# A change to a kernel

A Trainium2 kernel in raw Bass. Each change is traced through the code before it is run; then its result is given, and at the end why.

## The inputs

From the reference program:

~~~python
kernel_name = 'mk_xattn_seq_d4_seqx_r8_687a22'
~~~

The reference program's inputs, by name, type and shape:

~~~text
x: float32 [4, 256, 256]
ctx_2048: float32 [4, 64, 256]
mask_BxS2_ik0: int32 [4, 64]
mask_BxS2_bf1: bool [4, 64]
L0_xattn_q_w: float32 [256, 256]
L0_xattn_q_b: float32 [256]
L0_xattn_kv_w: float32 [256, 512]
L0_xattn_kv_b: float32 [512]
L0_xattn_out_w: float32 [256, 256]
L0_xattn_out_b: float32 [256]
L0_xattn_postnorm_w: float32 [256]
L0_xattn_mlp_w1: float32 [256, 1024]
L0_xattn_mlp_b1: float32 [1024]
L0_xattn_mlp_w2: float32 [1024, 256]
L0_xattn_mlp_b2: float32 [256]
L1_xattn_ln1_scale: float32 [256]
L1_xattn_ln1_offset: float32 [256]
L1_xattn_wq1: float32 [256, 2048]
L1_xattn_bq1: float32 [2048]
L1_xattn_wk1: float32 [256, 2048]
L1_xattn_bk1: float32 [2048]
L1_xattn_wv1: float32 [256, 2048]
L1_xattn_bv1: float32 [2048]
L1_xattn_wo1: float32 [2048, 256]
L1_xattn_bo1: float32 [256]
L1_xattn_bias_k1: float32 [1, 1, 16, 128]
L1_xattn_bias_v1: float32 [1, 1, 16, 128]
L1_xattn_ln2_scale: float32 [256]
L1_xattn_ln2_offset: float32 [256]
L1_xattn_wq2: float32 [256, 2048]
L1_xattn_bq2: float32 [2048]
L1_xattn_wk2: float32 [256, 2048]
L1_xattn_bk2: float32 [2048]
L1_xattn_wv2: float32 [256, 2048]
L1_xattn_bv2: float32 [2048]
L1_xattn_wo2: float32 [2048, 256]
L1_xattn_bo2: float32 [256]
L1_xattn_bias_k2: float32 [1, 1, 16, 128]
L1_xattn_bias_v2: float32 [1, 1, 16, 128]
L1_xattn_ln_mlp_scale: float32 [256]
L1_xattn_ln_mlp_offset: float32 [256]
L1_xattn_w_fc1: float32 [256, 1024]
L1_xattn_b_fc1: float32 [1024]
L1_xattn_w_fc2: float32 [1024, 256]
L1_xattn_b_fc2: float32 [256]
L2_xattn_ln1_w: float32 [256]
L2_xattn_ln1_b: float32 [256]
L2_xattn_q_w: float32 [256, 256]
L2_xattn_q_b: float32 [256]
L2_xattn_k_w: float32 [256, 256]
L2_xattn_k_b: float32 [256]
L2_xattn_v_w: float32 [256, 256]
L2_xattn_v_b: float32 [256]
L2_xattn_cproj_w: float32 [256, 256]
L2_xattn_cproj_b: float32 [256]
L2_xattn_ln2_w: float32 [256]
L2_xattn_ln2_b: float32 [256]
L2_xattn_fc_w: float32 [256, 1024]
L2_xattn_fc_b: float32 [1024]
L2_xattn_proj_w: float32 [1024, 256]
L2_xattn_proj_b: float32 [256]
L3_xattn_ln1_scale: float32 [256]
L3_xattn_ln1_offset: float32 [256]
L3_xattn_wq1: float32 [256, 2048]
L3_xattn_bq1: float32 [2048]
L3_xattn_wk1: float32 [256, 2048]
L3_xattn_bk1: float32 [2048]
L3_xattn_wv1: float32 [256, 2048]
L3_xattn_bv1: float32 [2048]
L3_xattn_wo1: float32 [2048, 256]
L3_xattn_bo1: float32 [256]
L3_xattn_bias_k1: float32 [1, 1, 16, 128]
L3_xattn_bias_v1: float32 [1, 1, 16, 128]
L3_xattn_ln2_scale: float32 [256]
L3_xattn_ln2_offset: float32 [256]
L3_xattn_wq2: float32 [256, 2048]
L3_xattn_bq2: float32 [2048]
L3_xattn_wk2: float32 [256, 2048]
L3_xattn_bk2: float32 [2048]
L3_xattn_wv2: float32 [256, 2048]
L3_xattn_bv2: float32 [2048]
L3_xattn_wo2: float32 [2048, 256]
L3_xattn_bo2: float32 [256]
L3_xattn_bias_k2: float32 [1, 1, 16, 128]
L3_xattn_bias_v2: float32 [1, 1, 16, 128]
L3_xattn_ln_mlp_scale: float32 [256]
L3_xattn_ln_mlp_offset: float32 [256]
L3_xattn_w_fc1: float32 [256, 1024]
L3_xattn_b_fc1: float32 [1024]
L3_xattn_w_fc2: float32 [1024, 256]
L3_xattn_b_fc2: float32 [256]
~~~

## The kernel

This version passes the check below. Parts that the changes do not touch are left out, as marked.

~~~python
import numpy as np
from contextlib import ExitStack
import concourse.bass as bass
from concourse import mybir
F32 = mybir.dt.float32
F32R = mybir.dt.float32r
I32 = mybir.dt.int32
U8 = mybir.dt.uint8
ACT = mybir.ActivationFunctionType
ALU = mybir.AluOpType
AX = mybir.AxisListType
P = 128
D = 256
DH = D // P
B = 4
S = 256
C = 64
TOK = B * S
TILES = TOK // P
H = 16
# ... lines 21 to 26 left out
VO = HD + 1
# ... lines 28 to 33 left out
COLS = {}
def _col(name, n):
    COLS[name] = (sum(w for _, w in COLS.values()), n)
for _v in ("bk", "bv", "bias_k", "bias_v"):
    for _l, _i in ATTN:
        _col(f"{_l}_{_v}{_i}", H)
# ... lines 40 to 57 left out
NCOLS = sum(w for _, w in COLS.values())
# ... lines 59 to 75 left out
def build(nc, t):
    ctx = ExitStack()
    with ctx:
        def sb(name, shape, dt=F32):
            return ctx.enter_context(nc.sbuf_tensor(name, shape, dt))
        def sem(name):
            return ctx.enter_context(nc.semaphore(name))
        x = sb("x", [P, TILES, D])
        ctxT = sb("ctxT", [P, 2, DH, B * C])
        cols = sb("cols", [P, NCOLS])
        brow = sb("brow", [P, len(ROWS), D])
        ident = sb("ident", [P, P])
        ones = sb("ones", [P, P])
# ... lines 89 to 103 left out
        kinT = arena[:, 2048:4608].rearrange("p (d b n) -> p d b n", d=DH, b=B)
        w0 = arena[:, 4608:5632].rearrange("p (w d n) -> p w d n", w=2, d=DH)
# ... lines 106 to 130 left out
        Q0 = first_q[:, :].rearrange("p (m j e n) -> p m j e n", m=2, j=4, e=2)
# ... lines 132 to 155 left out
        def pT0(n):
            k = n % 8
            if k < 4:
                return early_slots[:, k, :]
            if k == 4:
                return arena[:, 1024:1024 + VT0 * P]
            at = 2 * 4 * KEYS0 + (k - 5) * VT0 * P
            return late_slots[:, at:at + VT0 * P]
        mx = sb("mx", [P, 2, H])
        mx2 = sb("mx2", [P, 2, H])
        sm = sb("sm", [P, 2, H])
        rinv = sb("rinv", [P, 2, H])
        nb = sb("nb", [P, 2, 2])
        qT2 = arena[:, 4096:5120].rearrange("p (k m n) -> p k m n", k=2, m=4)
        on = arena[:, 5120:5632].rearrange("p (k n) -> p k n", k=2)
        oT = sb("oT", [P, 2, DH, P])
        hid = arena[:, 0:4096].rearrange("p (k f n) -> p k f n", k=2, f=FT)
        hidL = arena_r[:, 0:4096].rearrange("p (k f n) -> p k f n", k=2, f=FT)
        hidH = arena_r[:, 5632:9728].rearrange("p (k f n) -> p k f n", k=2, f=FT)
        ps = ctx.enter_context(nc.psum_tensor("ps", [P, 8, 512], F32))
        spare_k = nc.dram_tensor("spare_k", (B, 2, 2, P, KEYS0), F32).ap()
        spare_q = nc.dram_tensor("spare_q", (B, 2, 2, P, S), F32).ap()
        in_vec = sem("in_vec")
        in_vw0 = sem("in_vw0")
# ... lines 180 to 185 stand in the diff
        in_l2 = sem("in_l2")
        in_ring = [sem(f"in_ring{i}") for i in range(RING)]
        stored = sem("stored")
        pool_set = sem("pool_set")
        consts_ready = sem("consts_ready")
        mask_ready = sem("mask_ready")
        kvd_ready = sem("kvd_ready")
        xb_ready = sem("xb_ready")
        proj_ps = sem("proj_ps")
        proj_act = sem("proj_act")
        proj_dve = sem("proj_dve")
        s0_ps = sem("s0_ps")
        nb_ready = sem("nb_ready")
        p0_ready = sem("p0_ready")
        hl_out = [sem(f"hl_out{i}") for i in range(2)]
        in_k0 = [sem(f"in_k0_{i}") for i in range(2)]
        in_q0 = [sem(f"in_q0_{i}") for i in range(2)]
        q0_set = sem("q0_set")
        row_set = sem("row_set")
        w0_scaled = sem("w0_scaled")
        base_ps = sem("base_ps")
        base_copied = sem("base_copied")
        hl_ready = sem("hl_ready")
        v0_ps = sem("v0_ps")
        v0_ready = sem("v0_ready")
        pv0_ps = sem("pv0_ps")
        o0_ready = sem("o0_ready")
        rinv0_ready = sem("rinv0_ready")
        w0_pool = sem("w0_pool")
        t0_ps = sem("t0_ps")
        pt0_ready = sem("pt0_ready")
        kv_ps = sem("kv_ps")
        k_ready = sem("k_ready")
        k_rest = sem("k_rest")
        v_ready = sem("v_ready")
        g_ready = sem("g_ready")
        u_ready = sem("u_ready")
        wq_ready = sem("wq_ready")
        vpart_ready = sem("vpart_ready")
        vacc_ready = sem("vacc_ready")
# ... lines 226 to 271 left out
        def col(name, i=0, n=1):
            at = COLS[name][0] + i
            return cols[:, at:at + n]
        PASSES = ((0, 0), (0, 1), (1, 0))
        HALF = H // 2 * C
        def up_slot(l, b, f):
            if b == 0 and l > 0:
                bank, half = (((2, 4, 5, 6) if l == 2 else (0, 1, 2, 5))[f // 2], f % 2)
            else:
                bank, half = f // 2, f % 2
            return ps[:, bank, half * 256:(half + 1) * 256]
        TURN_M = ((7, 7), (7, 7), (4, 2), (7, 7))
        SCORES = ((0, 1), (2, 5))
        def turn_bank(l, b):
            return TURN_M[l][b] if b < 2 else 4
        JOBS = [("kc", m) for m in range(4)] + [("vc", b) for b in range(B)]
        NJ = len(JOBS)
        def step0(n):
            return n // 16, 4 * (n // 8 % 2) + n % 4, n // 4 % 2
        def base0_out(t):
            bank = 7 - t if t < 4 else 7
            return ps[:, bank, 0:S] if t % 2 else ps[:, bank, 0:KEYS0]
        def v0_out(b, j):
            if j < 2:
                return ps[:, 7 if b else 3, 256 * j:256 * j + 256]
# ... lines 297 to 311 stand in the diff
                sp.dma_start(w1[:, :, :], t["w1"][l]).then_inc(in_w1, 16)
                sp.dma_start(w2[:, :, :], t["w2"][l]).then_inc(in_w2, 16)
            def load_keys(a):
                if a >= 2:
                    sp.wait_ge(wq_ready, (a - 1) * H)
                sp.dma_start(lnb[:, a % 2, :, 0:D], t["lnb"][a]).then_inc(in_ln, 16)
                for h in range(H):
                    n = a * H + h
                    if n >= RING:
                        sp.wait_ge(vw_ps, n - RING + 1)
                        sp.wait_ge(vpart_ready, n - RING + 1)
                    sp.dma_start(ring[:, n % RING, :], t["heads"][a, h]).then_inc(in_ring[n % RING], 16)
            def spread0(b, m):
                q = 2 * b + m
                for w, (spare, at) in enumerate(((spare_k, slice(0, KEYS0)), (spare_q, slice(KEYS0, KEYS0 + S)))):
                    sp.wait_ge(hl_ready, 2 * q + w + 1)
                    sp.dma_start(spare[b, m].rearrange("c p n -> p c n"), HL[:, m, :, at].bitcast(F32))\
                        .then_inc(hl_out[w], 16)
                if b >= 1:
                    sp.wait_ge(s0_ps, 16 * (b - 1) + 8 * m + 8)
                if q == 0:
                    sp.wait_ge(mask_ready, 1)
                    sp.wait_ge(row_set, 32)
                sp.dma_start(K0[96:97, m, :, 0:C].bitcast(F32),
                             mask0[96:97, b * C:(b + 1) * C].bitcast(F32).unsqueeze(1).broadcast_to([1, 4, C]))\
                    .then_inc(in_k0[m], 16)
                sp.wait_ge(hl_out[0], 16 * (q + 1))
# ... lines 339 to 351 stand in the diff
            sp.wait_ge(pool_set, 1)
# ... lines 353 to 359 stand in the diff
            sp.dma_start(x[:, :, :], t["x"]).then_inc(in_w0, 16)
            sp.dma_start(brow[:, :, :], t["brow"]).then_inc(in_w0, 16)
            load_mlp(0)
            for b in range(1, B):
                spread0(b, 0)
                spread0(b, 1)
            sp.wait_ge(s0_ps, TILES * PAIRS)
            load_keys(0)
            load_mlp(1)
            load_keys(1)
            sp.wait_ge(vw_ps, 2 * H)
            sp.wait_ge(vpart_ready, 2 * H)
            sp.dma_start(wp2, t["wp2"]).then_inc(in_l2, 16)
            sp.dma_start(vw2, t["vw2"]).then_inc(in_l2, 16)
            sp.wait_ge(rows_done, rows_before("M1"))
            sp.dma_start(ctxD, t["ctxD"]).then_inc(in_l2, 16)
            load_mlp(2)
            sp.wait_ge(rows_done, rows_before("M2"))
            load_keys(2)
            load_mlp(3)
            load_keys(3)
            for b in range(B):
                sp.wait_ge(rows_done, rows_before("M3") + b + 1)
                sp.dma_start(t["out"][b], x[:, 2 * b:2 * b + 2, :]).then_inc(stored, 16)
            sp.wait_ge(stored, 16 * B)
        @block.gpsimd
        def _(pool):
            g = nc.gpsimd
            g.memset(ones[:, :], 1.0).then_inc(pool_set, 1)
            g.memset(V0, 0.0).then_inc(pool_set, 1)
            g.memset(ident[:, :], 0.0).then_inc(pool_set, 1)
            g.memset(e16q[:, :], 0.0).then_inc(pool_set, 1)
            pool.wait_ge(pool_set, 4)
            g.affine_select(out=ident[:, :], in_=ident[:, :], compare_op=ALU.not_equal, fill=1.0,
                            base=0, pattern=[[-1, P]], channel_multiplier=1).then_inc(pool_set, 1)
            g.memset(e16q[:, :].rearrange("p (q r) -> p q r", q=4)[:, :, HD:HD + 1], 1.0).then_inc(pool_set, 1)
            g.memset(lnb[:, :, 1, D:D + 1], 1.0).then_inc(pool_set, 1)
            pool.wait_ge(pool_set, 7)
# ... lines 398 to 422 left out
            def split_weights(l, j):
                c, high = j // 2, j % 2 == 0
                part = slice(c % 2 * 512, c % 2 * 512 + 512)
                two = slice(2 * (c - 4), 2 * (c - 4) + 2)
                w = w1[:, c // 2, part] if c < 4 else w2[:, two, :]
                wH = w1H[:, c // 2, part] if c < 4 else w2H[:, two, :]
                wL = w1L[:, c // 2, part] if c < 4 else w2L[:, two, :]
# ... lines 430 to 443 left out
            for n in range(TILES * PAIRS):
                pool.wait_ge(rinv0_ready, n + 1)
                w = prob0[:, n % 4, :].rearrange("p (e c) -> p e c", e=2)
                g.tensor_tensor(w, w, rinv[:, n % 2, 0:2].unsqueeze(2).broadcast_to([P, 2, KEYS0]), ALU.mult)\
# ... lines 448 to 459 left out
            def tokens(a):
                for n in range(TILES):
# ... lines 462 to 470 left out
                    g.tensor_tensor(pm, pm, rinv[:, k, 0:H // 2].unsqueeze(2).broadcast_to([P, H // 2, C]), ALU.mult)\
# ... lines 472 to 535 left out
        @block.tensor
        def _(pe):
            mm = nc.tensor.matmul
            def project():
                for n, (kind, i) in enumerate(JOBS):
# ... lines 541 to 543 left out
                    if kind == "kc":
                        for d in range(DH):
                            mm(o[:, 0:B * C], wp2[:, d, 512 + i * P:512 + (i + 1) * P], ctxT[:, 0, d, :],
                               start=(d == 0), stop=False)
                        mm(o[:, 0:B * C], e16q[:, :], mask2[:, :], start=False, stop=True).then_inc(proj_ps, 1)
                    else:
                        for d in range(DH):
                            m = mm(o[:, 0:D], ctxD[:, d, i, :], vw2[:, 0, d, :], start=(d == 0), stop=(d == 1))
                        m.then_inc(proj_ps, 1)
            def turn_m(l, b):
# ... lines 554 to 557 left out
                for d in range(DH):
                    for u in range(2):
                        at = d * 256 + u * P
                        last = nc.tensor.transpose(ps[:, turn_bank(l, b), at:at + P],
                                                   z[:, k, u, d * P:(d + 1) * P], ident[:, :])
                last.then_inc(zmT_ps, 1)
            def up(l, b, fs):
# ... lines 565 to 569 left out
                for f in fs:
                    if b >= 1 and f % 2 == 0:
                        pe.wait_ge(hid_ready, (n - 1) * FT + f + 2)
                    block = slice(f * P, (f + 1) * P)
                    o = up_slot(l, b, f)
                    for d in range(DH):
                        mm(o, w1H[:, d, block], hH[:, k, d, :], start=(d == 0), stop=False)
                        mm(o, w1H[:, d, block], hL[:, k, d, :], start=False, stop=False)
                        last = mm(o, w1L[:, d, block], hH[:, k, d, :], start=False, stop=(d == 1))
                    last.then_inc(f1_ps, 1)
                    if f == FT // 2 - 1 and 1 <= b < B - 1:
                        turn_m(l, b + 1)
            def down(l, b):
                n, k = l * B + b, b % 2
                if b == 0:
                    pe.wait_ge(w_split, 8 * l + 8)
                else:
                    pe.wait_ge(rows_done, rows_before(f"M{l}") + b)
                for u in range(2):
                    at = slice(u * P, (u + 1) * P)
                    for f in range(FT):
                        if u == 0 and f % 2 == 0:
                            pe.wait_ge(hidL_ready, (n * FT + f) // 2 + 1)
                        o = ps[:, 5 + u, 0:D]
                        mm(o, hidH[:, k, f, at], w2H[:, f, :], start=(f == 0), stop=False)
                        mm(o, hidH[:, k, f, at], w2L[:, f, :], start=False, stop=False)
                        last = mm(o, hidL[:, 1 - k, f, at], w2H[:, f, :], start=False, stop=(f == FT - 1))
                last.then_inc(f2_ps, 1)
            def attend0():
                N = TILES * PAIRS
                def base(t):
# ... lines 601 to 606 stand in the diff
                    last.then_inc(base_ps, 1)
                def values_of(b, j):
                    o = v0_out(b, j)
                    if j < 2:
                        for v in range(2):
                            for d in range(DH):
                                at = C * j + v * P
                                last = mm(o[:, v * P:(v + 1) * P], kinT[:, d, b, at:at + P], vw0[:, d, :, j, :],
                                          start=(d == 0), stop=(d == 1))
                    else:
                        for d in range(DH):
                            mm(o[0:C, 0:P], kinT[:, d, b, S:KEYS0], vw0[:, d, :, 0, :], start=(d == 0), stop=(d == 1))
                            last = mm(o[C:P, 0:P], kinT[:, d, b, 0:C], vw0[:, d, :, 1, :], start=(d == 0), stop=(d == 1))
                    last.then_inc(v0_ps, 1)
                def scores(n):
                    b, r, u = step0(n)
                    m, j = r // 4, r % 4
                    if n == 0:
                        pe.wait_ge(row_set, 32)
                    if n % 8 == 0:
                        pe.wait_ge(in_k0[m], 64 * (b + 1))
                        pe.wait_ge(in_q0[m], 96 * (b + 1))
# ... lines 629 to 632 left out
                    for e in range(2):
                        last = mm(ps[:, 2 * (n % 2) + e, 0:KEYS0], Q0[0:97, m, j, e, u * P:(u + 1) * P],
                                  K0[0:97, m, j, :], start=True, stop=True)
                    last.then_inc(s0_ps, 1)
                def turn(n):
                    pe.wait_ge(w0_pool, n + 1)
                    if n == 0:
                        pe.wait_ge(hl_ready, 4)
# ... lines 641 to 646 left out
                def values(n):
                    pe.wait_ge(pt0_ready, n + 4)
                    if n % 16 == 0:
                        pe.wait_ge(v0_ready, 3 * (n // 16) + 3)
                    if n % 8 == 0 and n > 0:
                        pe.wait_ge(o0_ready, n // 8)
                    for c in range(VT0):
                        for i in range(n, n + 4):
                            b, r, u = step0(i)
                            at = slice(32 * (r % 4), 32 * (r % 4) + 32)
                            last = mm(ps[at, 6, u * P:(u + 1) * P], V0[:, b, c, r, :], pT0(i)[:, c * P:(c + 1) * P],
                                      start=(c == 0), stop=(c == VT0 - 1))
                    last.then_inc(pv0_ps, 1)
                def output(g):
                    if g == 0:
                        pe.wait_ge(in_w0, 16 * 4)
                    pe.wait_ge(o0_ready, 2 * (g // 2 + 1))
                    bank = 6 if g == TILES - 2 else 7
                    for d in range(DH):
                        last = mm(ps[:, bank, 256:512], oT0[:, g // 2 % 2, g % 2, d, :], ow0[:, d, :],
                                  start=(d == 0), stop=(d == 1))
                    last.then_inc(o_ps, 1)
# ... lines 669 to 679 stand in the diff
                        if more:
                            pe.wait_ge(hl_ready, t + 2)
                        output(2 * (b - 1))
                    elif step == 6 and b >= 1:
                        pe.wait_ge(rows_done, 2 * (b - 1) + 1)
                        output(2 * (b - 1) + 1)
                    elif step == 8 and more:
                        if b >= 1:
                            pe.wait_ge(rows_done, 2 * b)
                        else:
                            pe.wait_ge(hl_ready, t + 2)
                        base(t + 2)
                    elif step == 10 and more:
                        pe.wait_ge(hl_ready, t + 3)
                        base(t + 3)
                    elif step == 12 and more:
                        pe.wait_ge(hl_ready, t + 4)
                        values_of(b + 1, 0)
                        values_of(b + 1, 1)
                    elif step == 14 and more:
                        pe.wait_ge(v0_ready, 3 * (b + 1) + 2)
                        values_of(b + 1, 2)
                for t in range(4):
                    base(t)
                pe.wait_ge(in_vw0, 16)
# ... lines 705 to 710 stand in the diff
                    if 3 <= i < N + 3:
                        turn(i - 3)
                    if i >= 7 and i % 4 == 3:
                        values(i - 7)
                    if i < N:
                        aside(i % 16, i // 16)
                    if i == N - 1:
                        turn_m(0, 0)
                    elif i == N:
                        pe.wait_ge(p0_ready, N - 1)
                        up(0, 0, range(0, 4))
                    elif i == N + 1:
                        pe.wait_ge(p0_ready, N)
                        turn_m(0, 1)
                        up(0, 0, range(4, FT))
                output(TILES - 2)
                pe.wait_ge(hm_ready, 2)
                output(TILES - 1)
            def heads_kv(a, h):
                n = a * H + h
                k, w = n % 2, ring[:, n % RING, :]
                pe.wait_ge(in_ring[n % RING], 16 * (n // RING + 1))
# ... lines 733 to 735 left out
                for d in range(DH):
                    mm(ps[:, k, 0:B * C], w[:, d * P:(d + 1) * P], ctxT[:, 0, d, :], start=(d == 0), stop=(d == 1))
                for d in range(DH):
                    last = mm(ps[:, k, 256:512], w[:, 256 + d * P:256 + (d + 1) * P], ctxT[:, h % 2, d, :],
                              start=(d == 0), stop=(d == 1))
                last.then_inc(kv_ps, 1)
            def turn_z(tile, n):
                k, at = tile % 2, 256 if tile == 1 else 0
# ... lines 744 to 746 left out
                for d in range(DH):
                    last = nc.tensor.transpose(ps[:, 7, at + d * P:at + (d + 1) * P],
                                               z[:, k, 0, d * P:(d + 1) * P], ident[:, :])
                last.then_inc(zT_ps, 1)
            def keys(a, seq):
                l, i = ATTN[a]
                def products(h):
# ... lines 754 to 759 left out
                    for d in range(DH):
                        for p, (c, e) in enumerate(PASSES):
                            last = mm(ps[:, 2 + k, d * B * C:(d + 1) * B * C], wq[:, k, c, d * P:(d + 1) * P], KT[:, k, e, :],
# ... lines 763 to 770 left out
                    for g in range(2):
                        last = mm(ps[:, 4 + k, g * D:(g + 1) * D], VT[:, k, g * P:(g + 1) * P],
# ... lines 773 to 781 left out
            def tokens(a, seq):
                base = seq * TILES
                pe.wait_ge(a_act, H * (a + 1))
                def constant_row():
                    pe.wait_ge(vacc_ready, H * (a + 1))
                    mm(ps[:, 6, 0:D], ones[:, :], vacc[:, :], start=True, stop=False)
                    mm(ps[:, 6, 0:D], ones[0:1, :], bo[:, a, :], start=False, stop=True).then_inc(crow_ps, 1)
                def scores(g):
# ... lines 790 to 794 left out
                    elif g >= 2:
                        pe.wait_ge(s_used, n - 1)
                    sl = slice(2 * (b % 2), 2 * (b % 2) + 2)
                    for half in range(2):
                        cols_of = slice(4 * half, 4 * half + 4)
                        for d in range(DH):
                            last = mm(ps[:, SCORES[k][half], :], hT[:, k, d, 0:P],
# ... lines 802 to 814 left out
                def output(g):
# ... lines 816 to 821 left out
                    for c in range(PAIRS):
                        last = mm(ps[:, 6, 0:D], pT[:, k, c, :], VW[:, b, c, :], start=(c == 0), stop=(c == PAIRS - 1))
# ... lines 824 to 828 left out
                for i in range(1, TILES + 1):
# ... lines 830 to 838 left out
                    elif a % 2 == 1:
# ... lines 840 to 854 left out
            def attend2(seq):
# ... lines 856 to 861 left out
                def queries(g):
# ... lines 863 to 865 left out
                    for m in range(4):
                        for d in range(DH):
                            last = mm(ps[:, 4, m * P:(m + 1) * P], wp2[:, d, m * P:(m + 1) * P], hT[:, g % 2, d, 0:P],
                                      start=(d == 0), stop=(d == 1))
                    last.then_inc(q_ps, 1)
                def scores(g):
                    k, b = g % 2, g // 2
                    pe.wait_ge(q_ready, g + 1)
                    for m in range(4):
                        last = mm(ps[:, m, 0:4 * C], qT2[:, k, m, :], KC[:, m, b, :], start=True, stop=True)
# ... lines 876 to 884 left out
                def values(g):
                    n, k, b = base + g, g % 2, g // 2
                    pe.wait_ge(pT_act, n + 1)
                    for r in range(PAIRS):
                        at = 256 + r % 4 * 2 * VO
                        last = mm(ps[:, r // 4, at:at + 2 * VO], pT[:, k, r, :],
                                  VC[:, b, r, :, :].rearrange("p e c -> p (e c)"), start=True, stop=True)
                    last.then_inc(pv_ps, 1)
                def output(g):
                    pe.wait_ge(oT_ready, g + 1)
                    for d in range(DH):
                        last = mm(ps[:, 3, 256:512], oT[:, g % 2, d, :], vw2[:, 1, d, :], start=(d == 0), stop=(d == 1))
# ... lines 897 to 917 left out
                for i in range(TILES + 3):
# ... lines 919 to 935 left out
                        turn_m(2, 0)
                    elif i == TILES + 1:
                        pe.wait_ge(hid_ready, 2 * B * FT + 2)
                        turn_m(2, 1)
                        up(2, 0, range(4, FT))
                    if i < TILES + 2:
                        turns(i + 2, i - 2)
                    if i == TILES:
                        up(2, 0, range(0, 4))
            def mlp(l):
                base = l * B
                for i in range(1, B + 1):
                    if i == 1 and l == 2:
                        up(l, i, range(0, 6))
                        pe.wait_ge(rows_done, rows_before(f"M{l}"))
                        up(l, i, range(6, FT))
                    elif i < B:
                        up(l, i, range(FT))
                    elif l % 2 == 0:
                        pe.wait_ge(hid_ready, (base + B - 1) * FT + 4)
                        heads_kv(l, 0)
                        heads_kv(l, 1)
# ... lines 958 to 963 stand in the diff
            keys(0, 0)
            tokens(0, 0)
            keys(1, 1)
            tokens(1, 1)
            mlp(1)
            attend2(2)
            mlp(2)
            keys(2, 3)
            tokens(2, 3)
            keys(3, 4)
            tokens(3, 4)
            mlp(3)
        def job_out(eng, copy, n):
            kind, i = JOBS[n]
            o = ps[:, n % 7, :]
            if kind == "kc":
                c = COLS["L2_k_b"][0] + i
                for j in range(4):
                    at = slice(32 * j, 32 * j + 32)
                    last = copy(KC[at, i, :, j * C:(j + 1) * C], o[at, 0:B * C].rearrange("p (b n) -> p b n", b=B),
                                cols[at, c:c + 1])
                return last
            ov = o[:, 0:D].rearrange("p (r e c) -> p r e c", r=PAIRS, e=2)
            copy(VC[0:C, i, :, 0, 0:HD], ov[0:C, :, 0, :], None)
            return copy(VC[C:P, i, :, 1, 0:HD], ov[C:P, :, 1, :], None)
        @block.scalar
        def _(act):
            a_ = nc.scalar.activation
            def copy(out, in_, bias):
                if bias is None:
                    return a_(out, in_, ACT.Copy)
                return a_(out, in_, ACT.Identity, bias=bias)
            act.wait_ge(pool_set, 1)
            a_(mx2[:, 0, 0:1], ones[:, 0:1], ACT.Exp)
            act.wait_ge(in_vec, 64)
            def base0(t):
                m, w = t // 2 % 2, t % 2
                b, at = t // 4, slice(KEYS0, KEYS0 + S) if w else slice(0, KEYS0)
                act.wait_ge(base_ps, t + 1)
                if b >= 1:
                    act.wait_ge(hl_out[w], 16 * (2 * (b - 1) + m + 1))
                if t == 1:
                    act.wait_ge(w0_scaled, 2)
                a_(HL[:, m, 0, at], base0_out(t), ACT.Identity,
                   bias=qb0[:, m:m + 1] if w else col("L0_k_b", m)).then_inc(base_copied, 1)
            def values_of0(b, j):
                act.wait_ge(v0_ps, 3 * b + max(j, 1) + 1)
                o = v0_out(b, j)
                if j < 2:
                    last = a_(V0[:, b, 3 * j:3 * j + 2, :, HD * j:HD * j + HD],
                              o.rearrange("p (t r c) -> p t r c", t=2, r=PAIRS), ACT.Copy)
                else:
                    a_(V0[0:C, b, 2, :, 0:HD], o[0:C, 0:P].rearrange("p (r c) -> p r c", r=PAIRS), ACT.Copy)
                    last = a_(V0[C:P, b, 2, :, HD:2 * HD], o[C:P, 0:P].rearrange("p (r c) -> p r c", r=PAIRS), ACT.Copy)
                last.then_inc(v0_ready, 1)
            def exp0(n):
                act.wait_ge(nb_ready, n + 1)
                if n >= 2:
                    act.wait_ge(rinv0_ready, n - 1)
                if n >= 4:
                    act.wait_ge(t0_ps, n - 3)
                for e in range(2):
                    last = a_(prob0[:, n % 4, e * KEYS0:(e + 1) * KEYS0], ps[:, 2 * (n % 2) + e, 0:KEYS0], ACT.Exp,
                              bias=nb[:, n % 2, e:e + 1], scale=-1.0, accum_out=sm[:, n % 2, e:e + 1])
                last.then_inc(p0_ready, 1)
            def values0(half):
# ... lines 1030 to 1035 left out
            def turned_o(n, bias, at):
                k = n % 2
                act.wait_ge(oT_ps, n + 1)
                for d in range(DH):
                    last = a_(oT[:, k, d, :], ps[:, 7, at + d * P:at + (d + 1) * P], ACT.Identity, bias=col(bias, d))
                last.then_inc(oT_ready, 1)
            MLP = (("L0_postnorm_w", "zero", "L0_mlp_b1", ACT.Gelu_apprx_tanh),
                   ("L1_ln_mlp_scale", "L1_ln_mlp_offset", "L1_b_fc1", ACT.Gelu),
                   ("L2_ln2_w", "L2_ln2_b", "L2_fc_b", ACT.Gelu_apprx_tanh),
                   ("L3_ln_mlp_scale", "L3_ln_mlp_offset", "L3_b_fc1", ACT.Gelu))
            def turned_m(l, b):
                n, k = l * B + b, b % 2
                scale, offset, _, _ = MLP[l]
                act.wait_ge(zmT_ps, n + 1)
                for dst in (hT, hH):
                    for d in range(DH):
                        last = a_(dst[:, k, d, :], ps[:, turn_bank(l, b), d * 256:(d + 1) * 256], ACT.Identity,
                                  scale=col(scale, d), bias=col(offset, d))
                last.then_inc(hm_ready, 1)
            def gelus(l, b, fs):
                n = l * B + b
                _, _, bias, gelu = MLP[l]
                for f in fs:
                    if f % 2 == 0:
                        act.wait_ge(f1_ps, n * FT + f + 2)
                    a_(hidH[:, b % 2, f, :], up_slot(l, b, f), gelu, bias=col(bias, f))
                    a_(hid[:, (b + 1) % 2, f, :], up_slot(l, b, f), gelu, bias=col(bias, f)).then_inc(hid_ready, 1)
                    if f == FT // 2 - 1 and 1 <= b < B - 1:
                        turned_m(l, b + 1)
# ... lines 1065 to 1079 stand in the diff
                        values_of0(b + 1, 1)
                    elif step == 14:
                        values_of0(b + 1, 2)
                if i == N - 1:
                    turned_m(0, 0)
                elif i == N + 1:
                    gelus(0, 0, range(0, 4))
                    turned_m(0, 1)
                elif i == N + 2:
                    gelus(0, 0, range(4, FT))
                if i >= 11 and i % 8 == 3:
                    values0(i // 8 - 1)
            def plus_one(n):
                at = 256 if n % TILES == 1 else 0
                act.wait_ge(zT_ps, n + (2 if n % TILES == 0 else 1))
                a_(hT[:, n % 2, :, 0:P], ps[:, 7, at:at + D].rearrange("p (d n) -> p d n", d=DH), ACT.Identity,
                   bias=ones[:, 0:1]).then_inc(h_ready, 1)
            def scaled(n, scale, offset, bank=7):
                k = n % 2
                act.wait_ge(zT_ps, n + 1)
                for d in range(DH):
                    last = a_(hT[:, k, d, 0:P], ps[:, bank, d * P:(d + 1) * P], ACT.Identity,
                              scale=col(scale, d), bias=col(offset, d))
# ... lines 1103 to 1108 left out
            def keys(a, seq):
# ... lines 1110 to 1112 left out
                for step in range(H + 1):
                    n = a * H + step
                    k = n % 2
                    if step < H:
# ... lines 1117 to 1125 left out
                        a_(vpart[:, k, :], ring[:, n % RING, WO:WO + D], ACT.Copy, scale=col(f"{l}_bias_v{i}", step))\
                            .then_inc(vpart_ready, 1)
                    if step >= 1:
                        n, h = n - 1, step - 1
# ... lines 1130 to 1137 left out
                    if step == 1:
# ... lines 1139 to 1170 left out
            def attend2(seq):
# ... lines 1172 to 1178 left out
                for i in range(TILES + 2):
# ... lines 1180 to 1199 left out
                    elif i == TILES:
# ... lines 1201 to 1204 left out
            keys(0, 0)
            tokens(0, 0)
            keys(1, 1)
            tokens(1, 1)
            mlp(1)
            attend2(2)
            mlp(2)
            keys(2, 3)
            tokens(2, 3)
            keys(3, 4)
            tokens(3, 4)
            mlp(3)
        @block.vector
        def _(dve):
            v = nc.vector
            steps = [0]
            def link(ins):
                steps[0] += 1
                ins.then_inc(dve_step, 1)
                dve.wait_ge(dve_step, steps[0])
            def copy(out, in_, bias):
                if bias is None:
# ... lines 1227 to 1233 stand in the diff
            at_k, at_bias = COLS["L1_bk1"][0], COLS["L1_bias_k1"][0]
            v.tensor_tensor(kvd[:, :, :].rearrange("p w n -> p (w n)"), cols[:, at_k:at_k + 8 * H],
                            cols[:, at_bias:at_bias + 8 * H], ALU.subtract).then_inc(kvd_ready, 1)
            link(v.tensor_copy(mask_f[:, :], mask_i[:, :]))
            v.tensor_scalar(mask0[:, :], mask_f[:, :], 0.0, -MASKED, ALU.is_equal, ALU.mult)
            link(v.tensor_copy(mask2[:, :], mask_u[:, :]))
            v.tensor_scalar(mask2[:, :], mask2[:, :], 0.0, MASKED, ALU.is_equal, ALU.mult).then_inc(mask_ready, 1)
            def split0(t):
                m, w = t // 2 % 2, t % 2
                at = slice(KEYS0, KEYS0 + S) if w else slice(0, KEYS0)
                dve.wait_ge(base_copied, t + 1)
# ... lines 1245 to 1251 stand in the diff
                if n >= 2:
                    dve.wait_ge(p0_ready, n - 1)
                j = 2 * (n % 2)
                v.tensor_reduce(nb[:, n % 2, :], ps[:, j:j + 2, 0:KEYS0], AX.X, ALU.min).then_inc(nb_ready, 1)
            def copy0(n):
                dve.wait_ge(t0_ps, n + 1)
                if n >= 8:
                    dve.wait_ge(pv0_ps, (n - 8) // 4 + 1)
                v.tensor_copy(pT0(n), ps[:, 4:6, :].rearrange("p q n -> p (q n)")[:, 0:VT0 * P]).then_inc(pt0_ready, 1)
            def invert0(n):
                k = n % 2
                dve.wait_ge(p0_ready, n + 1)
                if n >= 2:
                    dve.wait_ge(w0_pool, n - 1)
                v.reciprocal(rinv[:, k, 0:2], sm[:, k, 0:2]).then_inc(rinv0_ready, 1)
            def rows0(g):
                dve.wait_ge(o_ps, g + 1)
                dve.wait_ge(xb_ready, g + 1)
                bank = 6 if g == TILES - 2 else 7
                v.tensor_tensor(x0[:, g, :], ps[:, bank, 256:512], x0[:, g, :], ALU.add).then_inc(rows_done, 1)
            def spread(src, k, u, rms):
                if rms:
# ... lines 1274 to 1285 left out
                    last = spread(src[:, 2 * b + u, :], b % 2, u, rms)
                last.then_inc(var_ready, 1)
            def mlp_z(l, b):
                src, rms = (x0, True) if l == 0 else (x, False)
                k = b % 2
                if b >= 2:
                    dve.wait_ge(zmT_ps, l * B + b - 1)
                elif l >= 1:
                    dve.wait_ge(zT_ps, (1, 2, 4)[l - 1] * TILES + TILES - 1 + b)
                dve.wait_ge(rstd_ready, norms_before(f"M{l}") + b + 1)
                for u in range(2):
                    last = normalise(z[:, k, u, :], src[:, 2 * b + u, :], k, u, rms)
                last.then_inc(zm_ready, 1)
            def mlp_split(l, b):
                dve.wait_ge(hm_ready, l * B + b + 1)
                v.tensor_tensor(hL[:, b % 2, :, :], hT[:, b % 2, :, :], hH[:, b % 2, :, :].bitcast(F32), ALU.subtract)\
                    .then_inc(hs_ready, 1)
            N = TILES * PAIRS
            for i in range(N + 3):
                step, b = i % 16, i // 16
                if step in (5, 7) and 1 <= b < B:
                    rows0(2 * (b - 1) + (0 if step == 5 else 1))
                if i < N:
# ... lines 1309 to 1315 stand in the diff
                if i == 50:
                    dve.wait_ge(rows_done, 2)
                    mlp_spread(0, 0)
                elif i == 52:
                    dve.wait_ge(rows_done, 4)
                    mlp_spread(0, 1)
                elif i in (56, 58):
                    mlp_z(0, (i - 56) // 2)
                elif i == N:
                    mlp_split(0, 0)
            def weights(a, h):
                l, i = ATTN[a]
                n = a * H + h
                k = n % 2
                dve.wait_ge(in_ring[n % RING], 16 * (n // RING + 1))
                if h == 0:
                    dve.wait_ge(g_ready, a + 1)
                link(v.tensor_tensor_reduce(sq[:, :], ring[:, n % RING, 2 * D:WO], lnb[:, a % 2, 1, :], 1.0 / D, 0.0,
                                            ALU.mult, ALU.add, rho[:, k:k + 1]))
                dve.wait_ge(u_ready, n + 1)
                if n >= 2:
                    dve.wait_ge(a_ps, n - 1)
                link(v.tensor_scalar(wq[:, k, 0, :], u[:, k, :], rho[:, k:k + 1], None, ALU.add))
# ... lines 1339 to 1404 left out
            def tokens(a, seq):
                base = seq * TILES
                def softmax(g):
# ... lines 1408 to 1411 left out
                    part = [slice(0, H // 2), slice(H // 2, H)]
                    def of(stats, half):
                        return stats[:, k, part[half]].unsqueeze(2).broadcast_to([P, H // 2, C])
                    for half in range(2):
# ... lines 1416 to 1419 left out
                        link(v.tensor_reduce(mx[:, k, part[half]], main[half], AX.X, ALU.max))
# ... lines 1421 to 1429 left out
                    v.tensor_reduce(sm[:, k, part[0]], pm[0], AX.X, ALU.add)
                    dve.wait_ge(e_ready, n + 1)
                    link(v.tensor_reduce(sm[:, k, part[1]], pm[1], AX.X, ALU.add))
# ... lines 1433 to 1440 left out
                for g in range(TILES):
# ... lines 1442 to 1448 left out
                    elif a % 2 == 1 and g == TILES - 2:
# ... lines 1450 to 1452 left out
                    elif a % 2 == 1 and g == TILES - 1:
# ... lines 1454 to 1463 left out
            def attend2(seq):
# ... lines 1465 to 1470 left out
                def queries(g):
                    dve.wait_ge(q_ps, g + 1)
                    v.tensor_tensor(qT2[:, g % 2, :, :], ps[:, 4, :].rearrange("p (m n) -> p m n", m=4),
                                    col("L2_q_b", 0, 4).unsqueeze(2).broadcast_to([P, 4, P]), ALU.add)\
                        .then_inc(q_ready, 1)
                def values(g):
# ... lines 1477 to 1481 left out
                    v.tensor_tensor(on[:, k, :].rearrange("p (q h c) -> p q h c", q=2, h=PAIRS), o[:, :, :, 0:HD],
                                    rk.unsqueeze(3).broadcast_to([P, 2, PAIRS, HD]), ALU.mult).then_inc(on_ready, 1)
                tile_z("L2", base + 2, 2)
                queries(0)
                for i in range(TILES + 3):
# ... lines 1487 to 1490 left out
                    if i < TILES:
# ... lines 1492 to 1496 left out
                        v.tensor_tensor(pm, main, mj.unsqueeze(3).broadcast_to([P, 4, 4, C]), ALU.subtract)\
# ... lines 1498 to 1514 left out
                    elif i == TILES - 2:
# ... lines 1516 to 1518 left out
                    elif i == TILES - 1:
# ... lines 1520 to 1547 left out
def _layout(i):
    i = {k.replace("_xattn_", "_"): np.asarray(v) for k, v in i.items()}
# ... lines 1550 to 1553 left out
    kinT = _halves(np.ascontiguousarray(kin.reshape(B * KEYS0, D).T)).reshape(P, DH, B, KEYS0)
# ... lines 1555 to 1557 left out
    cols = np.zeros((P, NCOLS), f)
    for name, (at, n) in COLS.items():
# ... lines 1560 to 1563 left out
        elif name == "L0_v_b":
            v = kvb[:, 1].reshape(n, P).T
        elif name == "L2_q_b":
            v = _padded_bias(i[name], 1.0)
        elif name == "L2_k_b":
# ... lines 1569 to 1571 left out
        cols[:, at:at + n] = v
    brow = np.stack([i[r] for r in ROWS])
    heads = np.zeros((4, H, P, WIDTH), f)
    for a, (l, k) in enumerate(ATTN):
# ... lines 1576 to 1581 left out
    return {
        "ctxT": np.stack([_halves(cT), _halves(cTs)], axis=1),
        "ctxD": _halves(cD).reshape(P, DH, B, 2 * C),
        "kinT": kinT,
        "x": np.ascontiguousarray(i["x"].reshape(TILES, P, D).transpose(1, 0, 2)),
        "cols": cols,
# ... lines 1588 to 1590 left out
        "w0": np.stack([_halves(np.ascontiguousarray(kvw[:, :, 0])), _halves(i["L0_q_w"])], axis=1),
# ... lines 1592 to 1601 left out
def kernel(**inputs):
# ... lines 1603 to 1610 left out
    t["mask_i"] = t["mask_i"].broadcast_to([P, B * C])
    t["brow"] = t["brow"].unsqueeze(0).broadcast_to([P, len(ROWS), D])
    t["lnb"] = [t["lnb"][a].unsqueeze(0).broadcast_to([P, 2, D]) for a in range(4)]
# ... lines 1614 to 1618 left out
~~~

## The check

Each version is built for the chip and then run in the instruction-level simulator with its race detector on. The run must end, and the outputs must be finite and agree with the reference within bounds. A version can fail by a data race, a semaphore race, a deadlock, NaN or inf, wrong values, a read of memory that it has not written, or a refusal by the build. The simulator fills memory that was never written with NaN and refuses most reads of bytes that still belong to an earlier tile.

## Change 1, to the kernel above

~~~diff
--- before.py
+++ after.py
@@ -180,6 +180,7 @@
         in_kin = sem("in_kin")
         in_w0 = sem("in_w0")
         in_base = sem("in_base")
+        in_w0q = sem("in_w0q")
         in_w1 = sem("in_w1")
         in_w2 = sem("in_w2")
         in_ln = sem("in_ln")
@@ -297,15 +298,24 @@
             return ps[:, 7 if b else 2, 0:P]
         block = ctx.enter_context(nc.Block())
         SEQ = (0, 1, 3, 4)
+        def spread_q(eng, b, m):
+            for block, part in enumerate((0, 0, 1)):
+                for e in range(2):
+                    at = 32 * block + 16 * e
+                    eng.dma_start(Q0[at:at + 16, m, :, e, :].bitcast(F32),
+                                  spare_q[b, m, part].rearrange("(j e q) n -> e q j n", j=4, e=2)[e])\
+                        .then_inc(in_q0[m], 16)
         @block.sync
         def _(sp):
-            sp.dma_start(w0, t["w0"]).then_inc(in_base, 16)
+            sp.dma_start(w0[:, 0, :, :], t["w0"][:, 0, :, :]).then_inc(in_base, 16)
             sp.dma_start(kinT[:, :, 0, :], t["kinT"][:, :, 0, :]).then_inc(in_base, 16)
+            sp.dma_start(w0[:, 1, :, :], t["w0"][:, 1, :, :]).then_inc(in_w0q, 16)
             sp.dma_start(cols[:, :], t["cols"]).then_inc(in_vec, 16)
             sp.dma_start(mask_i[:, :], t["mask_i"]).then_inc(in_vec, 16)
             sp.dma_start(mask_u[:, :], t["mask_u"]).then_inc(in_vec, 16)
             sp.dma_start(bo[:, :, :], t["bo"]).then_inc(in_vec, 16)
             sp.dma_start(arena[:, 10752:11264].rearrange("p (d n) -> p d n", d=DH), t["vw0"]).then_inc(in_vw0, 16)
+            sp.dma_start(kinT[:, :, 1, :], t["kinT"][:, :, 1, :]).then_inc(in_kin, 16)
             def load_mlp(l):
                 if l > 0:
                     sp.wait_ge(rows_done, rows_before(f"M{l - 1}") + B)
@@ -339,13 +349,9 @@
                 for block, part in enumerate((0, 1, 0)):
                     sp.dma_start(K0[32 * block:32 * block + 32, m, :, :].bitcast(F32),
                                  spare_k[b, m, part].rearrange("(j q) n -> q j n", j=4)).then_inc(in_k0[m], 16)
-                sp.wait_ge(hl_out[1], 16 * (q + 1))
-                for block, part in enumerate((0, 0, 1)):
-                    for e in range(2):
-                        at = 32 * block + 16 * e
-                        sp.dma_start(Q0[at:at + 16, m, :, e, :].bitcast(F32),
-                                     spare_q[b, m, part].rearrange("(j e q) n -> e q j n", j=4, e=2)[e])\
-                            .then_inc(in_q0[m], 16)
+                if q > 0:
+                    sp.wait_ge(hl_out[1], 16 * (q + 1))
+                    spread_q(sp, b, m)
             sp.wait_ge(q0_set, 1)
             sp.dma_start(K0[96:97, :, :, :].bitcast(F32).rearrange("p m j n -> p (m j n)"),
                          first_q[0:1, 0:2 * 4 * KEYS0].bitcast(F32)).then_inc(row_set, 16)
@@ -353,7 +359,7 @@
             sp.dma_start(first_q[96:97, :].bitcast(F32).rearrange("p (k n) -> p k n", n=P),
                          ones[96:97, :].unsqueeze(1).broadcast_to([1, 32, P])).then_inc(row_set, 16)
             spread0(0, 0)
-            sp.dma_start(kinT[:, :, 1:B, :], t["kinT"][:, :, 1:B, :]).then_inc(in_kin, 16)
+            sp.dma_start(kinT[:, :, 2:B, :], t["kinT"][:, :, 2:B, :]).then_inc(in_kin, 16)
             spread0(0, 1)
             sp.dma_start(ctxT[:, :, :, :], t["ctxT"]).then_inc(in_w0, 16)
             sp.dma_start(ow0, t["ow0"]).then_inc(in_w0, 16)
@@ -601,6 +607,8 @@
                     b, m, w = t // 4, t // 2 % 2, t % 2
                     if t == 1:
                         pe.wait_ge(w0_scaled, 1)
+                    if t == 4 or t == 8:
+                        pe.wait_ge(in_kin, 4 * t)
                     for d in range(DH):
                         last = mm(base0_out(t), w0[:, w, d, m * P:(m + 1) * P], kinT[:, d, b, C * w:KEYS0],
                                   start=(d == 0), stop=(d == 1))
@@ -669,11 +677,10 @@
                 def aside(step, b):
                     more = b + 1 < B
                     t = 4 * (b + 1)
-                    if step == 0 and more:
-                        pe.wait_ge(in_kin, 16)
+                    if step == 0 and more and b >= 1:
                         pe.wait_ge(v0_ready, 3 * b + 3)
                         base(t)
-                    elif step == 2 and more:
+                    elif step == 2 and more and b >= 1:
                         pe.wait_ge(hl_ready, t + 1)
                         base(t + 1)
                     elif step == 4 and b >= 1:
@@ -705,6 +712,11 @@
                 for j in range(3):
                     values_of(0, j)
                 pe.wait_ge(consts_ready, 1)
+                pe.wait_ge(hl_ready, 4)
+                base(4)
+                pe.wait_ge(hl_ready, 5)
+                base(5)
+                keep_warm(8, D)
                 for i in range(N + 4):
                     if i < N:
                         scores(i)
@@ -958,6 +970,12 @@
                     if i == 1:
                         pe.wait_ge(rows_done, rows_before(f"M{l}"))
                     down(l, i - 1)
+            def keep_warm(n, cols):
+                for _ in range(n):
+                    mm(ps[:, 6, 0:cols], ones[:, :], ones[:, :].unsqueeze(1).broadcast_to([P, cols // P, P]),
+                       start=True, stop=True)
+            pe.wait_ge(pool_set, 1)
+            keep_warm(9, P)
             pe.wait_ge(in_base, 32)
             attend0()
             mlp(0)
@@ -1065,15 +1083,20 @@
             N = TILES * PAIRS
             for t in range(4):
                 base0(t)
+            act.wait_ge(q0_set, 1)
+            act.wait_ge(hl_out[1], 16)
+            spread_q(act, 0, 0)
             act.wait_ge(consts_ready, 1)
             for j in range(3):
                 values_of0(0, j)
+            base0(4)
+            base0(5)
             for i in range(N + 4):
                 step, b = i % 16, i // 16
                 if i < N:
                     exp0(i)
                 if b + 1 < B:
-                    if step in (0, 2, 8, 10):
+                    if step in (8, 10) or (b >= 1 and step in (0, 2)):
                         base0(4 * (b + 1) + (0, 2, 8, 10).index(step))
                     elif step == 12:
                         values_of0(b + 1, 0)
@@ -1227,7 +1250,7 @@
                     return v.tensor_copy(out, in_)
                 return v.tensor_scalar(out, in_, bias, None, ALU.add)
             v.memset(Q0[0:96, :, :, :, :].bitcast(F32), 0.0).then_inc(q0_set, 1)
-            dve.wait_ge(in_base, 32)
+            dve.wait_ge(in_w0q, 16)
             v.tensor_scalar(w0[:, 1, :, :], w0[:, 1, :, :], -1.0 / HD, None, ALU.mult).then_inc(w0_scaled, 1)
             dve.wait_ge(in_vec, 64)
             v.tensor_scalar(qb0[:, :], col("L0_q_b", 0, DH), -1.0 / HD, None, ALU.mult).then_inc(w0_scaled, 1)
@@ -1245,7 +1268,7 @@
                 v.scalar_tensor_tensor(HL[:, m, 1, at], base0_out(t),
                                        qb0[:, m:m + 1] if w else col("L0_k_b", m), HL[:, m, 0, at].bitcast(F32),
                                        ALU.add, ALU.subtract).then_inc(hl_ready, 1)
-            for t in range(4):
+            for t in range(6):
                 split0(t)
             def max0(n):
                 dve.wait_ge(s0_ps, n + 1)
@@ -1309,7 +1332,7 @@
                     max0(i)
                 if 1 <= i <= N:
                     invert0(i - 1)
-                if step in (1, 3, 9, 11) and b + 1 < B:
+                if b + 1 < B and (step in (9, 11) or (b >= 1 and step in (1, 3))):
                     split0(4 * (b + 1) + (1, 3, 9, 11).index(step))
                 if i >= 3:
                     copy0(i - 3)
~~~

### Trace

1. Hunks in order.
- New semaphore `in_w0q`.
- `spread_q(eng, b, m)`: six DMAs from `spare_q` into `Q0`, incrementing `in_q0[m]`.
- SP start: `w0` is split in two (`in_base`, `in_w0q`), and `kinT` for b=1 is loaded early on `in_kin`.
- `spread0`: the `hl_out[1]` wait and the Q0 spread are dropped for q=0.
- `kinT` 2:B is now the second DMA on `in_kin`.
- `base(t)` waits `in_kin` 16 at t=4 and 32 at t=8.
- `aside`: steps 0 and 2 are skipped for b=0. Base(4), base(5) and `keep_warm(8, D)` (bank 6) come before the loop.
- A PE warm-up of nine matmuls on bank 6 comes first.
- ACT waits `q0_set` 1 and `hl_out[1]` 16, issues `spread_q(act, 0, 0)`, then runs `base0(4)` and `base0(5)` early.
- DVE waits `in_w0q` 16, splits t=0..5 early, and its loop skips steps 1 and 3 for b=0.

2. Split of `w0`. Base(0) reads `w0[:, 0]` and kinT b=0 behind `pe.wait_ge(in_base, 32)`, which is the full count of two DMAs. DVE scales `w0[:, 1]` after `in_w0q` 16, its only DMA. Base(1) waits `w0_scaled` 1. Every reader has its writer.

3. Warm-up. `ones` is written by the first Pool memset, `pool_set` 1. That semaphore has several Pool increments, but the first belongs to `ones`, and ACT and SP already use the same wait. The warm-up output is bank 6, at most 256 columns, with start=True. The moving operand [P, 2, 128] and stationary [P, 128] are legal f32 SBUF reads. Base(1) then writes bank 6 on the same engine. The second warm-up also writes bank 6, where base0_out(1) was read by ACT and DVE. `hl_ready` 4 and 5 come after both reads. The first bank-6 use after it, `values(0)`, starts its own group. This closes.

4. Early base(4) and base(5). Both use bank 7 (`7 - t if t < 4 else 7`). Base(0) was there; `hl_ready` 4 covers its readers. Base(5) waits `hl_ready` 5, after DVE has read base(4). The v0 outputs for b=0 are in banks 3 and 2, so there is no overlap.

5. The removed `v0_ready` 3 wait at step 0. It used to stand after scores(0), before scores(1), which writes banks 2 and 3 where v0_out(0, j) lies. Is that order kept? `hl_ready` 5 needs `base_copied` 5, which comes from ACT's base0(4), after `values_of0(0, 0..2)` in ACT's strict FIFO. PE waits `hl_ready` 5 before the loop. The ordering holds through that chain.

6. Counts and cycles. ACT base0(4) waits `base_ps` 5 and `hl_out[0]` 16; base0(5) waits `hl_out[1]` 16. SP issues both stores after `hl_ready` 1 and 2, which are reached from t=0 and 1. PE needs `in_kin` 16, issued early. DVE's split0(4) needs `base_copied` 5. After the move, b=0 still makes t=4,5 early and 6,7 at steps 8 and 10, so `hl_ready` t+2 = 6 matches. `in_q0[0]` gets six DMAs, 96. No cycle appears.

7. Who else touches the bytes ACT's spread writes? `Q0` is a view of `first_q`, m outermost, 2·4·2·256 = 4096 columns. For m=0 it is columns 0 to 2047. The first DMA of `spread_q` has at=0, so it writes partitions 0 to 15, including partition 0. SP issues before `spread0(0, 0)`: `sp.dma_start(K0[96:97, ...], first_q[0:1, 0:2 * 4 * KEYS0]...).then_inc(row_set, 16)`. With KEYS0 = 320 it reads partition 0, columns 0 to 2559, as zeros. The two overlap in partition 0, within columns 0 to 2047.

8. Is the read ordered before the write? Before the change all Q0 spreads sat on SP, after `sp.wait_ge(row_set, 32)` in the q=0 branch. Now ACT waits only `q0_set` 1 (the DVE memset) and `hl_out[1]` 16. SP's stores stand at the top of `spread0`:
- for w=0 and w=1, wait `hl_ready` 2q+w+1 and start the store;
- only afterwards, `sp.wait_ge(row_set, 32)`.
So `hl_out[1]` is issued before SP has seen `row_set`. Its completion shows the row DMA was issued, not that it finished. The Trainium skill's DMA page says that DMAs through one engine or queue are not ordered by that and that the dependent one must wait on the first one's completion semaphore. ACT never waits `row_set`. The read of the zero row and the write of query values have no semaphore between them. If the write wins, K0 row 96 would hold wrong values, but the missing order is itself a race.

9. The row fill of `first_q[96:97]` is on partition 96; the spread covers partitions 0 to 95, so only the zero-row read matters.

10. Semaphore `hl_out[1]`. SP no longer waits for 16 in q=0. It goes on to `spread0(0, 1)` and starts the second `hl_out[1]` store after `hl_ready` 4. ACT's wait for 16 is not ordered before that, so increments from two stores can fill the 16. The DMA page warns of this for two DMAs in flight on one semaphore. This is a second fault.

11. Semaphore `in_kin`. kinT b=1 and kinT 2:B both increment it. SP starts the second after `hl_out[0]` 16 and `row_set` 32, neither of which waits for the first kinT load or for PE's wait of 16 in base(4). The increments can mix there too. The wait of 32 for t=8 is a full count.

12. Weighing. Three missing orders trace to moving work off SP's serial chain: the `first_q` row read against ACT's Q0 write, and the mixed increments on `hl_out[1]` and `in_kin`. The memory conflict is met as soon as ACT issues its first Q0 DMA. The second `hl_out[1]` store and the second kinT load land their increments around or after that. The forecast is a data race on partition 0 of `first_q`, with a semaphore race the nearest alternative. A pass would need same-queue completion order to be accepted.

Verdict before the run: it fails with a data race (chance of passing: 17 in 100).

### Result

The version failed with a semaphore race.

~~~text
SemaphoreRace: SP (I-80) increments semaphore 127:hl_out1 from 16 to 32 and is not ordered after Activation (I-7217)'s wait for it >= 16, which can be met by SP (I-68) (incremented it to 16) and also by this update: on hardware the wait may pass after either.
~~~

## Trying a fix

Step 10 found this: SP I-80 is the second `hl_out[1]` store, I-68 the first, I-7217 ACT's wait for 16. SP must wait for 16 before that store, even at q=0. Steps 8 and 11 need likewise `row_set` 32 on ACT and `in_kin` 16 before SP's second load.

~~~diff
--- before.py
+++ after.py
@@ -350,6 +350,6 @@
                     sp.dma_start(K0[32 * block:32 * block + 32, m, :, :].bitcast(F32),
                                  spare_k[b, m, part].rearrange("(j q) n -> q j n", j=4)).then_inc(in_k0[m], 16)
+                sp.wait_ge(hl_out[1], 16 * (q + 1))
                 if q > 0:
-                    sp.wait_ge(hl_out[1], 16 * (q + 1))
                     spread_q(sp, b, m)
             sp.wait_ge(q0_set, 1)
@@ -360,4 +360,5 @@
                          ones[96:97, :].unsqueeze(1).broadcast_to([1, 32, P])).then_inc(row_set, 16)
             spread0(0, 0)
+            sp.wait_ge(in_kin, 16)
             sp.dma_start(kinT[:, :, 2:B, :], t["kinT"][:, :, 2:B, :]).then_inc(in_kin, 16)
             spread0(0, 1)
@@ -1085,4 +1086,5 @@
                 base0(t)
             act.wait_ge(q0_set, 1)
+            act.wait_ge(row_set, 32)
             act.wait_ge(hl_out[1], 16)
             spread_q(act, 0, 0)
~~~

Each later increment now follows the increments that the earlier wait counted, and ACT's Q0 write follows both row DMAs. `in_q0[0]` keeps 96, and its next increments follow `s0_ps` 8. All new waits are on DMAs that SP has already issued without needing ACT's spread, so no cycle appears. The remaining risk is a hidden conflict around the early kinT load or the early bases, likely only if a left-out line touches those bytes. Chance of passing: 86 in 100.

The patched version passed the check.

The run confirms that the patched version passes; it was not run on a chip. The unconditional `sp.wait_ge(hl_out[1], 16 * (q + 1))` cures the fault and gives up the overlap of the first `spare_q` store with SP's later issues at q=0. The cause's "Steps 8 and 11 need likewise" is false: the full counts of later stores already gave both orders, so those two waits are not needed. No run tested either alone.

## Why change 1 failed

An increment that a wait does not count, but by which the wait can also be met, must be ordered after the wait or after the increments it counted. Before the change SP itself executed `sp.wait_ge(hl_out[1], 16 * (q + 1))` at q=0, which gave the second order. A chip could be harmed: by the Trainium skill's DMA page, a mix of engine completions from both stores can fill the count, so `spread_q(act, 0, 0)` could read stale `spare_q`.

The trace in hindsight. Step 10 has the real cause; step 12 ranked it below a race that does not hold. Step 8 took only "not ordered" from the DMA page. Within one queue of one engine, a later packet's write comes after an earlier packet's read, and the row DMA only reads `first_q`. The later `spare_q` store has 128 partitions outermost on both sides, so it runs on all 16 engines, and its full count, which ACT awaits, covers that read. The patch's `row_set` wait on ACT repeats that order.

Step 11 is also false as a fault. Before issuing the second kinT load, SP waits `hl_out[0]` 16. That store was issued after the first kinT load, and by strongly ordered increments its full count follows that load's writes and increments. `in_kin` thus stands at 16 already, and the patch's wait on it adds nothing. That the checker reasons the same way is likely. For `hl_out[1]`, in the failing version, no wait by SP on anything issued after the first store precedes the second.

To carry over. When a DMA completion wait moves from the issuing engine to another engine, check whether the issuer can now start the next DMA on that semaphore ordered neither after the first DMA's completion nor after the moved wait. For a suspected write over a DMA's source, check whether a later full-width DMA on the same queue, already awaited, shows that the read is finished.
